# A change to a kernel

A Trainium2 kernel in raw Bass. Each change is traced through the code before it is run; then its result is given, and at the end why.

## The inputs

From the reference program:

~~~python
kernel_name = 'mk_recurrent_d1_jaxref_r8_937da6'
~~~

The reference program's inputs, by name, type and shape:

~~~text
L0_attn_x: float32 [8, 1024, 128]
L0_attn_x_proj_w: float32 [64, 128]
L0_attn_dt_proj_w: float32 [128, 32]
L0_attn_dt_proj_b: float32 [128]
L0_attn_A_log: float32 [128, 16]
L0_attn_D: float32 [128]
L0_attn_x_proj_b_w: float32 [64, 128]
L0_attn_dt_proj_b_w: float32 [128, 32]
L0_attn_dt_proj_b_b: float32 [128]
L0_attn_A_b_log: float32 [128, 16]
L0_attn_D_b: float32 [128]
L0_ffn_k0: bool [256, 512]
L0_ffn_k1: bool [512, 512]
L0_ffn_k2: bool [512, 128]
L0_ffn_s0: float32 []
L0_ffn_s1: float32 []
L0_ffn_s2: float32 []
~~~

## The kernel

This version passes the check below.

~~~python
from contextlib import ExitStack
import concourse.bass as bass
from concourse import mybir
F32 = mybir.dt.float32
F32R = mybir.dt.float32r
U8 = mybir.dt.uint8
ALU = mybir.AluOpType
ACT = mybir.ActivationFunctionType
AX = mybir.AxisListType
P = 128
BANK = 512
EPS = 1e-5
EXP_AND_LN = "natural_log_exp_and_others"
LOG_SLACK = 7e-8
def after(eng, sem, count):
    if isinstance(count, int) and count <= 0:
        return
    eng.wait_ge(sem, count)
def build_scan_and_gate(nc, x, x_proj, dt_proj, dt_bias, A_log, D_skip, k0, k1, k2, scales, out):
    NB, L, D = x.shape
    S = A_log[0].shape[1]
    R = dt_proj[0].shape[1]
    F = k0.shape[1]
    CH = P // S
    GROUPS = D // CH
    UNITS = 2 * GROUPS
    HALVES = L // BANK
    TILES = L // P
    TH = TILES // HALVES
    FM = F // P
    QUADS = 4
    Q = P // QUADS
    PER_Q = GROUPS // QUADS
    NH = 8
    NCG = 8
    ND = 4
    AHEAD = 2
    NU = 4
    LEAD = 9
    assert D == P and F == BANK and HALVES == 2 and GROUPS == 16
    assert NB > 2 and UNITS % NCG == 0 and UNITS % NH == 0
    def group(k):
        return PER_Q * (k % QUADS) + k // QUADS
    U = UNITS
    body = [
        (0, (9, 9, 9, 10), "net1", 2, 0), (0, (10, 10, 10, 10), "net1", 3, 0), (0, (11, 11, 12, 12), "net2", 0, 0),
        (0, (13,), "net0", 1, 1), (0, (14,), "net0", 0, 1), (0, (15,), "net0", 2, 1), (0, (16,), "net0", 3, 1),
        (1, (17,), "turn", 0, 0), (1, (17,), "turn", 0, 1), (1, (18,), "delta", 0, 0), (1, (18,), "delta", 0, 1),
        (0, (21, 21, 21, 21), "net1", 0, 1),
        (0, (22, 22, 22, 24), "net1", 1, 1), (0, (24, 24, 24, 24), "net1", 2, 1),
        (0, (25, 25, 25, 25), "net1", 3, 1), (1, (26,), "C", 0, 0), (1, (26,), "C", 0, 1),
        (0, (28, 28, 29, 29), "net2", 0, 1), (1, (29,), "net0", 0, 0), (1, (30,), "net0", 1, 0),
        (1, (31,), "net0", 2, 0), (1, (U + 1,), "net0", 3, 0), (1, (U + 2,), "delta", 1, 0),
        (1, (U + 2,), "delta", 1, 1), (1, (U + 3, U + 3, U + 3, U + 4), "net1", 0, 0), (1, (U + 5, U + 5, U + 5, U + 5), "net1", 1, 0), (0, (U + 6,), "store", 0, 0),
        (0, (U + 6,), "store", 0, 1), (1, (U + 8,), "C", 1, 0), (1, (U + 8,), "C", 1, 1)]
    AT = dict(
        u_1=9, statistics=9, aggregate=11, rough_rstd=12,
        inverse=13, normalise=14, exp_0=19, small_0=20, log_0=22,
        log1p_0=23, softplus_0=23, u_0=26, silu=30,
        exp_1=U + 3, small_1=U + 3, log_1=U + 5, log1p_1=U + 6,
        softplus_1=U + 6, skip_term=U + 6, gate_y=U + 3)
    start = [(1, tuple(min(u, UNITS - 2) for u in units) if step == "net0" else units, step, arg, half)
             for ahead, units, step, arg, half in body if ahead == 1]
    end = [step for step in body if step[0] == 0]
    SETUP = 3
    FIRST_CONSTANTS = 27
    with ExitStack() as ctx:
        def sb(name, shape, dt=F32):
            return ctx.enter_context(nc.sbuf_tensor(name, shape, dt))
        def sem(name):
            return ctx.enter_context(nc.semaphore(name))
        ident = sb("ident", [P, P])
        gather = sb("gather", [P, PER_Q, Q])
        gather_at = sb("gather_at", [P, CH])
        skip_diag = sb("skip_diag", [P, P])
        w0 = sb("w0", [P, F])
        w1 = sb("w1", [P, FM, F])
        w2 = sb("w2", [P, FM, D])
        xp_sb = sb("xp_sb", [R + 2 * S, 2, D])
        dt_sb = sb("dt_sb", [D, 2, R])
        dtT = sb("dtT", [R, 2, D])
        w_delta = sb("w_delta", [D, 2, D])
        w_B = sb("w_B", [D, 2, P])
        w_C = sb("w_C", [D, 2, P])
        neg_A = sb("neg_A", [P, 2, GROUPS])
        a_nat = sb("a_nat", [GROUPS, 2, P])
        a_sc = sb("a_sc", [GROUPS, 2, P])
        a_in = sb("a_in", [P, 2, GROUPS])
        bias_dt = sb("bias_dt", [D, 2])
        skips = sb("skips", [D, 3])
        s_in = sb("s_in", [P, 3])
        s_net = sb("s_net", [P, 3])
        eps = sb("eps", [P, 1])
        half_eps = sb("half_eps", [P, 1])
        x_in = sb("x_in", [P, TILES, D])
        x_res = sb("x_res", [P, TILES, D])
        xnT = sb("xnT", [D, L])
        stats = sb("stats", [P, TILES, 6])
        moments = sb("moments", [P, TILES, 2])
        rough = sb("rough", [P, TILES])
        square = sb("square", [P, TILES])
        half_var = sb("half_var", [P, TILES])
        neg_mean = sb("neg_mean", [P, TILES])
        one_and_half = sb("one_and_half", [P, TILES])
        rstd = sb("rstd", [P, TILES])
        shift = sb("shift", [P, TILES])
        h1 = sb("h1", [P, FM, BANK])
        h2 = sb("h2", [P, FM, BANK])
        gate = sb("gate", [D, L])
        ez = sb("ez", [D, L])
        small = sb("small", [D, L])
        delta = sb("delta", [D, L])
        delta_rows = nc.dram_tensor("delta_rows", [2, D, L], F32).ap()
        d_rep = sb("d_rep", [P, ND, L])
        pos = sb("pos", [D, L])
        u = sb("u", [D, 2, L])
        u_rows = nc.dram_tensor("u_rows", [2, D, L], F32).ap()
        u_rep = sb("u_rep", [P, NU, L])
        C_rep = [sb(f"C_rep{d}", [P, L]) for d in range(2)]
        h = sb("h", [P, NH, L])
        ch = sb("ch", [P, NCG, L])
        k_in = ch[:, NCG - 1, :].bitcast(U8)
        k1_in = k_in[:, 0:FM * F].rearrange("p (t n) -> p t n", n=F)
        k0_in = k_in[:, FM * F:(FM + 2) * F].rearrange("p (t n) -> p t n", n=F)
        k2_in = k_in[:, (FM + 2) * F:(FM + 2) * F + FM * D].rearrange("p (t n) -> p t n", n=D)
        decay = ctx.enter_context(nc.psum_tensor("decay", [P, HALVES, BANK], F32))
        B_rep = ctx.enter_context(nc.psum_tensor("B_rep", [P, L], F32))
        y = ctx.enter_context(nc.psum_tensor("y", [P, L], F32))
        work = [ctx.enter_context(nc.psum_tensor(f"work{n}", [P, BANK], F32)) for n in range(2)]
        proj_loaded = sem("proj_loaded")
        small_loaded = sem("small_loaded")
        nets_loaded = sem("nets_loaded")
        x_loaded = sem("x_loaded")
        moved = sem("moved")
        ident_zero = sem("ident_zero")
        ident_ready = sem("ident_ready")
        a_ordered = sem("a_ordered")
        gather_zero = sem("gather_zero")
        gather_summed = sem("gather_summed")
        gather_ready = sem("gather_ready")
        dve_step = sem("dve_step")
        act_step = sem("act_step")
        work_full = [sem(f"work_full{n}") for n in range(2)]
        setup_taken = [sem(f"setup_taken{n}") for n in range(2)]
        moments_ready = sem("moments_ready")
        stats_ready = sem("stats_ready")
        log_var_ready = sem("log_var_ready")
        rough_ready = sem("rough_ready")
        newton_step = sem("newton_step")
        xn_ready = sem("xn_ready")
        xnT_ready = sem("xnT_ready")
        z_taken = sem("z_taken")
        e_ready = sem("e_ready")
        ln_ready = sem("ln_ready")
        slope_ready = sem("slope_ready")
        small_ready = sem("small_ready")
        log1p_ready = sem("log1p_ready")
        delta_ready = sem("delta_ready")
        u_ready = sem("u_ready")
        delta_stored = sem("delta_stored")
        d_rep_loaded = [sem(f"d_rep_loaded{n}") for n in range(ND)]
        B_ready = sem("B_ready")
        C_ready = sem("C_ready")
        h1_ready = sem("h1_ready")
        h2_ready = sem("h2_ready")
        net_out = sem("net_out")
        gate_ready = sem("gate_ready")
        a_ready = [sem(f"a_ready{n}") for n in range(HALVES)]
        u_stored = sem("u_stored")
        u_rep_loaded = [sem(f"u_rep_loaded{n}") for n in range(NU)]
        bx_ready = sem("bx_ready")
        scanned = [sem(f"scanned{n}") for n in range(HALVES)]
        ch_ready = sem("ch_ready")
        summed = sem("summed")
        gated_ready = sem("gated_ready")
        out_ready = sem("out_ready")
        def cols(half):
            return slice(half * BANK, (half + 1) * BANK)
        def steps(s, k):
            half = k if s < GROUPS else HALVES - 1 - k
            return half, slice(half * BANK, (half + 1) * BANK)
        def taken(i, ahead, units, step, arg, half):
            b = i + ahead
            if step in ("net0", "net1"):
                return (h1_ready if step == "net0" else h2_ready), FM * (HALVES * b + half) + arg + 1
            if step in ("delta", "C"):
                return {"delta": z_taken, "C": C_ready}[step], HALVES * (2 * b + arg) + half + 1
            return {"turn": xnT_ready, "net2": net_out, "store": out_ready}[step], HALVES * b + half + 1
        class Section:
            def __init__(self, steps, first, per_batch=0):
                self.steps, self.first, self.per_batch = steps, first, per_batch
            def parts(self, unit, i):
                for p, (ahead, units, step, arg, half) in enumerate(self.steps):
                    for t, u in enumerate(units):
                        if u == unit:
                            yield i + ahead, step, arg, half, (self.first + p) % 2, p, t
            def results(self, unit, i):
                for p, (ahead, units, step, arg, half) in enumerate(self.steps):
                    if units[-1] == unit:
                        n = self.first + p
                        yield i + ahead, step, arg, half, n % 2, n // 2 + i * (self.per_batch // 2)
        assert len(body) % 2 == 0
        opening = Section(start, SETUP)
        looped = Section(body, SETUP + len(start), len(body))
        closing = Section(end, SETUP + len(start) + (NB - 1) * len(body))
        block = ctx.enter_context(nc.Block())
        @block.sync
        def _(sp):
            def load_x(b):
                after(sp, xnT_ready, HALVES * b)
                sp.dma_start(x_in[:], x[b].rearrange("(j p) d -> p j d", p=P)).then_inc(x_loaded, 16)
            def load_residual(b):
                after(sp, moved, 16 * (1 + HALVES) * b)
                sp.dma_start(x_res[:], x[b].rearrange("(j p) d -> p j d", p=P)).then_inc(moved, 16)
            def store_delta(b, d):
                after(sp, delta_ready, 2 * b + d + 1)
                sp.dma_start(delta_rows[d], delta[:]).then_inc(delta_stored, 16)
            def store_u(b, d):
                after(sp, u_ready, 2 * b + d + 1)
                sp.dma_start(u_rows[d], u[:, d, :]).then_inc(u_stored, 16)
            def spread_u(b, s):
                n = UNITS * b + s
                d, g = s // GROUPS, group(s % GROUPS)
                if s % GROUPS == 0:
                    after(sp, u_stored, 16 * (2 * b + d + 1))
                else:
                    after(sp, bx_ready, n - NU + (2 if s % GROUPS == GROUPS - 1 else 1))
                sp.dma_start(u_rep[:, s % NU, :],
                             u_rows[d, g * CH:(g + 1) * CH, :].unsqueeze(0).to_broadcast([S, CH, L]))\
                    .then_inc(u_rep_loaded[s % NU], 16)
            def spread_delta(b, s):
                n = UNITS * b + s
                d, g = s // GROUPS, group(s % GROUPS)
                if s % GROUPS == 0:
                    after(sp, delta_stored, 16 * (2 * b + d + 1))
                else:
                    after(sp, a_ready[HALVES - 1], n - ND + (2 if s % GROUPS == GROUPS - 1 else 1))
                sp.dma_start(d_rep[:, s % ND, :],
                             delta_rows[d, g * CH:(g + 1) * CH, :].unsqueeze(0).to_broadcast([S, CH, L]))\
                    .then_inc(d_rep_loaded[s % ND], 16)
            def store(b):
                for half in range(HALVES):
                    after(sp, out_ready, HALVES * b + half + 1)
                    sp.dma_start(out[b, half * BANK:(half + 1) * BANK, :].rearrange("(j p) d -> p j d", p=P),
                                 x_res[:, half * TH:(half + 1) * TH, :]).then_inc(moved, 16)
            load_x(0)
            for d in range(2):
                sp.dma_start(xp_sb[:, d, :], x_proj[d]).then_inc(proj_loaded, 16)
                sp.dma_start(dt_sb[:, d, :], dt_proj[d]).then_inc(proj_loaded, 16)
                sp.dma_start(a_nat[:, d, :], A_log[d].rearrange("(g c) s -> g (c s)", c=CH)).then_inc(proj_loaded, 16)
            for d in range(2):
                sp.dma_start(bias_dt[:, d:d + 1], dt_bias[d].rearrange("(p a) -> p a", a=1)).then_inc(small_loaded, 16)
                sp.dma_start(skips[:, d:d + 1], D_skip[d].rearrange("(p a) -> p a", a=1)).then_inc(small_loaded, 16)
            for n in range(3):
                sp.dma_start(s_in[:, n:n + 1], scales[n].partition_broadcast(P)).then_inc(small_loaded, 16)
            sp.dma_start(k0_in, k0.rearrange("(t p) n -> p t n", p=P)).then_inc(nets_loaded, 16)
            sp.dma_start(k1_in, k1.rearrange("(t p) n -> p t n", p=P)).then_inc(nets_loaded, 16)
            sp.dma_start(k2_in, k2.rearrange("(t p) n -> p t n", p=P)).then_inc(nets_loaded, 16)
            def units(i, now=True, following=True, more=True):
                for s in range(LEAD, UNITS + LEAD):
                    m = s + AHEAD
                    if (now and m < UNITS) or (following and m >= UNITS):
                        spread_delta(*((i, m) if m < UNITS else (i + 1, m - UNITS)))
                        spread_u(*((i, m) if m < UNITS else (i + 1, m - UNITS)))
                    if s == AT["u_1"] and now:
                        store_delta(i, 1)
                    if s == AT["u_1"] + 1 and now:
                        store_u(i, 1)
                    if s == AT["u_1"] + 3 and now:
                        load_residual(i)
                    if s == AT["normalise"] + 6 and following and more:
                        load_x(i + 2)
                    if s == AT["u_0"] and following:
                        store_delta(i + 1, 0)
                    if s == AT["u_0"] + 1 and following:
                        store_u(i + 1, 0)
                    if s == UNITS + 7 and now:
                        store(i)
            units(-1, now=False)
            with sp.Fori(0, NB - 2) as i:
                units(i)
            units(NB - 2, more=False)
            units(NB - 1, following=False)
            sp.wait_ge(moved, 16 * (1 + HALVES) * NB)
        @block.gpsimd
        def _(pool):
            pool.memset(ident[:], 0.0).then_inc(ident_zero, 1)
            pool.wait_ge(ident_zero, 1)
            pool.affine_select(out=ident[:], in_=ident[:], compare_op=ALU.not_equal, fill=1.0, base=0,
                               pattern=[[-1, P]], channel_multiplier=1).then_inc(ident_ready, 1)
            pool.memset(gather[:], 0.0).then_inc(gather_zero, 1)
            def inverse(b):
                after(pool, rough_ready, b + 1)
                pool.tensor_tensor(square[:], rough[:], rough[:], ALU.mult).then_inc(newton_step, 1)
                after(pool, newton_step, 5 * b + 1)
                pool.tensor_tensor(square[:], square[:], half_var[:], ALU.mult).then_inc(newton_step, 1)
                after(pool, newton_step, 5 * b + 2)
                pool.tensor_tensor(square[:], square[:], one_and_half[:], ALU.add).then_inc(newton_step, 1)
                after(pool, newton_step, 5 * b + 3)
                pool.tensor_tensor(rstd[:], square[:], rough[:], ALU.mult).then_inc(newton_step, 1)
                after(pool, newton_step, 5 * b + 4)
                pool.tensor_tensor(shift[:], neg_mean[:], rstd[:], ALU.mult).then_inc(newton_step, 1)
            def small_log1p(phase):
                after(pool, slope_ready, phase + 1)
                pool.tensor_tensor(small[:], small[:], ez[:], ALU.mult).then_inc(small_ready, 1)
            def softplus(b, d):
                after(pool, log1p_ready, 2 * b + d + 1)
                pool.tensor_tensor(delta[:], delta[:], pos[:], ALU.add).then_inc(delta_ready, 1)
            def times_C(b, s):
                n = UNITS * b + s
                after(pool, scanned[HALVES - 1], n + 1)
                after(pool, summed, UNITS // QUADS * b + (s - NCG) // QUADS + 1)
                if s % GROUPS == 0:
                    after(pool, C_ready, HALVES * (2 * b + s // GROUPS + 1))
                pool.tensor_tensor(ch[:, s % NCG, :], h[:, s % NH, :], C_rep[s // GROUPS][:], ALU.mult)\
                    .then_inc(ch_ready, 1)
            def units(i, first, last, now=True, following=True):
                for s in range(first, last):
                    if (now and s <= UNITS) or (following and s > UNITS):
                        times_C(*((i, s - 1) if s <= UNITS else (i + 1, s - 1 - UNITS)))
                    if s == AT["inverse"] and following:
                        inverse(i + 1)
                    if s == AT["small_0"] and following and now:
                        small_log1p(2 * (i + 1))
                    if s == AT["softplus_0"] and following and now:
                        softplus(i + 1, 0)
                    if s == AT["small_1"] and following:
                        small_log1p(2 * (i + 1) + 1)
                    if s == AT["softplus_1"] and following:
                        softplus(i + 1, 1)
            units(-1, LEAD, UNITS + LEAD, now=False)
            with pool.Fori(0, NB - 1) as i:
                units(i, LEAD, UNITS + LEAD)
            units(NB - 1, LEAD, UNITS + 1, following=False)
        @block.scalar
        def _(act):
            act.preload_act_table_set(EXP_AND_LN)
            def finish_constants():
                act.wait_ge(setup_taken[1], 1)
                act.activation(neg_A[:], a_in[:], ACT.Exp).then_inc(act_step, 1)
                act.wait_ge(act_step, 1)
                act.mul(neg_A[:], neg_A[:], -1.0).then_inc(act_step, 1)
                act.mul(s_net[:, 0:1], s_in[:, 0:1], 4.0).then_inc(act_step, 1)
                act.mul(s_net[:, 1:2], s_in[:, 1:2], 2.0).then_inc(act_step, 1)
                act.mul(s_net[:, 2:3], s_in[:, 2:3], 1.0).then_inc(act_step, 1)
                act.wait_ge(act_step, 5)
            def decay_half(b, s, k):
                n = UNITS * b + s
                g = group(s % GROUPS)
                after(act, d_rep_loaded[s % ND], 16 * (UNITS // ND * b + s // ND + 1))
                after(act, scanned[k], n)
                act.activation(decay[:, k, :], d_rep[:, s % ND, steps(s, k)[1]], ACT.Exp,
                               scale=neg_A[:, s // GROUPS, g:g + 1])\
                    .then_inc(a_ready[k], 1)
            def evacuate(b, step, arg, half, bank, use):
                after(act, work_full[bank], use + 1)
                src = work[bank]
                if step == "turn":
                    after(act, u_ready, 2 * b)
                    act.copy(xnT[:, cols(half)], src[:]).then_inc(xnT_ready, 1)
                elif step == "delta":
                    phase = 2 * b + arg
                    after(act, delta_ready, phase)
                    after(act, small_ready, phase)
                    act.activation(ez[:, cols(half)], src[:], ACT.Abs, bias=bias_dt[:, arg:arg + 1])
                    act.activation(pos[:, cols(half)], src[:], ACT.Relu, bias=bias_dt[:, arg:arg + 1])\
                        .then_inc(z_taken, 1)
                elif step == "C":
                    act.copy(C_rep[arg][:, cols(half)], src[:]).then_inc(C_ready, 1)
                elif step == "net0":
                    act.activation(h1[:, arg, :], src[:], ACT.Relu, scale=s_net[:, 0:1]).then_inc(h1_ready, 1)
                elif step == "net1":
                    act.activation(h2[:, arg, :], src[:], ACT.Relu, scale=s_net[:, 1:2]).then_inc(h2_ready, 1)
                elif step == "net2":
                    act.copy(gate[:, cols(half)], src[:]).then_inc(net_out, 1)
            def silu(b):
                after(act, net_out, HALVES * (b + 1))
                act.activation(gate[:], gate[:], ACT.Silu, scale=s_net[:, 2:3]).then_inc(gate_ready, 1)
                act.preload_act_table_set(EXP_AND_LN)
            def rough_rstd(b):
                after(act, moments_ready, b + 1)
                act.activation(rough[:], moments[:, :, 1], ACT.Ln, bias=eps[:, 0:1]).then_inc(log_var_ready, 1)
                after(act, log_var_ready, b + 1)
                act.activation(half_var[:], moments[:, :, 1], ACT.Identity, scale=-0.5, bias=half_eps[:, 0:1])
                act.activation(neg_mean[:], moments[:, :, 0], ACT.Identity, scale=-1.0)
                act.activation(rough[:], rough[:], ACT.Exp, scale=-0.5).then_inc(rough_ready, 1)
            def normalise(b):
                after(act, newton_step, 5 * (b + 1))
                for j in range(TILES):
                    last = act.activation(x_in[:, j, :], x_in[:, j, :], ACT.Identity, scale=rstd[:, j:j + 1],
                                          bias=shift[:, j:j + 1])
                last.then_inc(xn_ready, 1)
            def exp_of(phase):
                after(act, z_taken, HALVES * (phase + 1))
                act.activation(ez[:], ez[:], ACT.Exp, scale=-1.0).then_inc(e_ready, 1)
                after(act, e_ready, phase + 1)
                after(act, log1p_ready, phase)
                act.activation(small[:], ez[:], ACT.Identity, scale=-0.5, bias=1.0).then_inc(slope_ready, 1)
            def log_of(b, d):
                after(act, u_ready, 2 * b + d)
                after(act, delta_stored, 16 * (2 * b + d))
                act.activation(delta[:], ez[:], ACT.Ln, bias=1.0).then_inc(ln_ready, 1)
            def units(i, sec, first, last, now=True, following=True):
                for s in range(first, last):
                    if (now and s <= UNITS) or (following and s > UNITS):
                        decay_half(*((i, s - 1) if s <= UNITS else (i + 1, s - 1 - UNITS)), 1)
                    if (now and s < UNITS) or (following and s >= UNITS):
                        decay_half(*((i, s) if s < UNITS else (i + 1, s - UNITS)), 0)
                    for b, step, arg, half, bank, use in sec.results(s, i):
                        if step != "store":
                            evacuate(b, step, arg, half, bank, use)
                    if s == AT["silu"] and now:
                        silu(i)
                    if s == AT["rough_rstd"] and following:
                        rough_rstd(i + 1)
                        if not now:
                            act.wait_ge(small_loaded, 16 * 7)
                    if s == AT["normalise"] and following and now:
                        normalise(i + 1)
                    if s == AT["exp_0"] and following:
                        exp_of(2 * (i + 1))
                    if s == AT["log_0"] and following:
                        log_of(i + 1, 0)
                        if not now:
                            finish_constants()
                    if s == AT["exp_1"] and following:
                        exp_of(2 * (i + 1) + 1)
                    if s == AT["log_1"] and following:
                        log_of(i + 1, 1)
            units(-1, opening, LEAD, UNITS + LEAD, now=False)
            with act.Fori(0, NB - 1) as i:
                units(i, looped, LEAD, UNITS + LEAD)
            units(NB - 1, closing, LEAD, UNITS + LEAD, following=False)
        @block.vector
        def _(dve):
            dve.memset(half_eps[:], -0.5 * EPS)
            dve.memset(one_and_half[:], 1.5)
            dve.memset(eps[:], EPS).then_inc(dve_step, 1)
            dve.wait_ge(proj_loaded, 16 * 6)
            for d in range(2):
                last = dve.tensor_copy(a_sc[:, d, :].rearrange("g (s c) -> g s c", c=CH),
                                       a_nat[:, d, :].rearrange("g (c s) -> g s c", s=S))
            last.then_inc(a_ordered, 1)
            def statistics(b):
                after(dve, x_loaded, 16 * (b + 1))
                for j in range(TILES):
                    last = dve.bn_stats(stats[:, j, :], x_in[:, j, :])
                last.then_inc(stats_ready, 1)
            def aggregate():
                for j in range(TILES):
                    last = dve.bn_aggr(moments[:, j, :], stats[:, j, :])
                last.then_inc(moments_ready, 1)
            def prepare_projections():
                dve.wait_ge(work_full[0], 1)
                for d in range(2):
                    for w, at in ((w_B, R), (w_C, R + S)):
                        src = work[0][:, d * (R + 2 * S) + at:d * (R + 2 * S) + at + S]
                        last = dve.tensor_copy(w[:, d, :].rearrange("p (s c) -> p s c", c=CH),
                                               src.unsqueeze(2).to_broadcast([D, S, CH]))
                last.then_inc(setup_taken[0], 1)
                dve.wait_ge(work_full[1], 1)
                dve.tensor_copy(a_in[:].rearrange("p d g -> p (d g)"), work[1][:, 2 * D:2 * D + 2 * GROUPS])
                dve.tensor_copy(dtT[:].rearrange("r d m -> r (d m)"), work[1][0:R, 0:2 * D])\
                    .then_inc(setup_taken[1], 1)
            def normalise_first():
                dve.wait_ge(newton_step, 5)
                for j in range(TILES):
                    last = dve.tensor_scalar(x_in[:, j, :], x_in[:, j, :], rstd[:, j:j + 1], shift[:, j:j + 1],
                                             ALU.mult, ALU.add)
                last.then_inc(xn_ready, 1)
            def finish_weights():
                dve.wait_ge(work_full[0], 2)
                dve.tensor_copy(w_delta[:].rearrange("r d m -> r (d m)"), work[0][:, 0:2 * D])\
                    .then_inc(setup_taken[0], 1)
                dve.wait_ge(nets_loaded, 16 * 3)
                dve.tensor_tensor(w0[:], k0_in[:, 0, :], k0_in[:, 1, :], ALU.subtract).then_inc(dve_step, 1)
                dve.tensor_scalar(w1[:], k1_in, 2.0, -1.0, ALU.mult, ALU.add).then_inc(dve_step, 1)
                dve.tensor_scalar(w2[:], k2_in, 2.0, -1.0, ALU.mult, ALU.add).then_inc(dve_step, 1)
                dve.wait_ge(small_loaded, 16 * 7)
                dve.tensor_tensor(skips[:, 2:3], skips[:, 0:1], skips[:, 1:2], ALU.add).then_inc(dve_step, 1)
                dve.wait_ge(ident_ready, 1)
                dve.wait_ge(dve_step, 5)
                dve.tensor_scalar(skip_diag[:], ident[:], skips[:, 2:3], None, ALU.mult).then_inc(dve_step, 1)
                dve.tensor_reduce(gather_at[:], ident[:].rearrange("p (s c) -> p c s", c=CH), AX.X, ALU.add)\
                    .then_inc(gather_summed, 1)
                dve.wait_ge(gather_zero, 1)
                dve.wait_ge(gather_summed, 1)
                for r in range(PER_Q):
                    last = dve.tensor_copy(gather[:, r, r * CH:(r + 1) * CH], gather_at[:])
                last.then_inc(gather_ready, 1)
            def first_softplus():
                dve.wait_ge(slope_ready, 1)
                dve.tensor_tensor(small[:], small[:], ez[:], ALU.mult).then_inc(small_ready, 1)
                log1p(0, 0)
                dve.wait_ge(log1p_ready, 1)
                dve.tensor_tensor(delta[:], delta[:], pos[:], ALU.add).then_inc(delta_ready, 1)
            def log1p(b, d):
                after(dve, ln_ready, 2 * b + d + 1)
                after(dve, small_ready, 2 * b + d + 1)
                dve.scalar_tensor_tensor(out=delta[:], in0=delta[:], scalar=-LOG_SLACK, in1=small[:],
                                         op0=ALU.add, op1=ALU.max).then_inc(log1p_ready, 1)
            def delta_times_x(b, d):
                after(dve, delta_ready, 2 * b + d + 1)
                after(dve, xnT_ready, HALVES * (b + 1))
                dve.tensor_tensor(u[:, d, :], delta[:], xnT[:], ALU.mult).then_inc(u_ready, 1)
            def input_term(b, s):
                n = UNITS * b + s
                after(dve, u_rep_loaded[s % NU], 16 * (UNITS // NU * b + s // NU + 1))
                if s % GROUPS == 0:
                    after(dve, B_ready, 2 * b + s // GROUPS + 1)
                after(dve, ch_ready, n - NH + 1)
                dve.tensor_tensor(h[:, s % NH, :], u_rep[:, s % NU, :], B_rep[:], ALU.mult).then_inc(bx_ready, 1)
            def scan(b, s, k):
                n = UNITS * b + s
                half, t = steps(s, k)
                into = h[:, s % NH, t]
                a = decay[:, k, :]
                if s >= GROUPS:
                    into, a = h[:, s % NH, (half + 1) * BANK - 1:(half * BANK or None) and half * BANK - 1:-1], \
                        decay[:, k, ::-1]
                after(dve, a_ready[k], n + 1)
                if k == 0:
                    after(dve, bx_ready, n + 1)
                    initial = 0.0
                else:
                    after(dve, scanned[0], n + 1)
                    edge = BANK - 1 if s < GROUPS else BANK
                    initial = h[:, s % NH, edge:edge + 1]
                dve.tensor_tensor_scan(into, a, into, initial, ALU.mult, ALU.add).then_inc(scanned[k], 1)
            def gate_y(b):
                after(dve, summed, UNITS // QUADS * (b + 1))
                after(dve, gate_ready, b + 1)
                dve.tensor_tensor(gate[:], y[:], gate[:], ALU.mult).then_inc(gated_ready, 1)
            def add_residual(b, half, bank, use):
                after(dve, work_full[bank], use + 1)
                after(dve, moved, 16 * (1 + HALVES) * b + 16)
                dve.tensor_tensor(x_res[:, half * TH:(half + 1) * TH, :],
                                  work[bank][:].rearrange("p (j d) -> p j d", d=D),
                                  x_res[:, half * TH:(half + 1) * TH, :], ALU.add).then_inc(out_ready, 1)
            def units(i, sec, first, last, now=True, following=True):
                for s in range(first, last):
                    if s == AT["aggregate"] and following:
                        after(dve, stats_ready, i + 2)
                        after(dve, xn_ready, i + 1)
                    if (now and s < UNITS) or (following and s >= UNITS):
                        input_term(*((i, s) if s < UNITS else (i + 1, s - UNITS)))
                    if (now and s <= UNITS) or (following and s > UNITS):
                        scan(*((i, s - 1) if s <= UNITS else (i + 1, s - 1 - UNITS)), 1)
                    if (now and s < UNITS) or (following and s >= UNITS):
                        scan(*((i, s) if s < UNITS else (i + 1, s - UNITS)), 0)
                    if s == AT["statistics"] and following:
                        statistics(i + 1)
                    if s == AT["aggregate"] and following:
                        aggregate()
                        if not now:
                            prepare_projections()
                    if s == AT["inverse"] and not now:
                        normalise_first()
                        finish_weights()
                    if s == AT["log1p_0"] and following:
                        if now:
                            log1p(i + 1, 0)
                        else:
                            first_softplus()
                    if s == AT["u_0"] and following:
                        delta_times_x(i + 1, 0)
                    if s == AT["log1p_1"] and following:
                        log1p(i + 1, 1)
                    if s == AT["u_1"] and now:
                        delta_times_x(i, 1)
                    if s == AT["gate_y"] and now:
                        gate_y(i)
                    for b, step, arg, half, bank, use in sec.results(s, i):
                        if step == "store":
                            add_residual(b, half, bank, use)
            units(-1, opening, LEAD, UNITS + LEAD, now=False)
            with dve.Fori(0, NB - 1) as i:
                units(i, looped, LEAD, UNITS + LEAD)
            units(NB - 1, closing, LEAD, UNITS + LEAD, following=False)
        @block.tensor
        def _(pe):
            pe.wait_ge(proj_loaded, 16 * 6)
            pe.wait_ge(ident_ready, 1)
            pe.wait_ge(a_ordered, 1)
            W = R + 2 * S
            for d in range(2):
                last = pe.transpose(work[0][:, d * W:(d + 1) * W], xp_sb[:, d, :], ident[0:W, 0:W])
            last.then_inc(work_full[0], 1)
            for d in range(2):
                last = pe.transpose(work[1][0:R, d * D:(d + 1) * D], dt_sb[:, d, :], ident[:])
            for d in range(2):
                last = pe.transpose(work[1][:, 2 * D + d * GROUPS:2 * D + (d + 1) * GROUPS],
                                    a_sc[:, d, :], ident[0:GROUPS, 0:GROUPS])
            last.then_inc(work_full[1], 1)
            pe.wait_ge(setup_taken[0], 1)
            pe.wait_ge(setup_taken[1], 1)
            for d in range(2):
                last = pe.matmul(work[0][:, d * D:(d + 1) * D], xp_sb[0:R, d, :], dtT[:, d, :],
                                 start=True, stop=True)
            last.then_inc(work_full[0], 1)
            def replicate_B(b, d):
                after(pe, xnT_ready, HALVES * (b + 1))
                after(pe, bx_ready, UNITS * b + GROUPS * d)
                for half in range(HALVES):
                    last = pe.matmul(B_rep[:, cols(half)], w_B[:, d, :], xnT[:, cols(half)], start=True, stop=True)
                last.then_inc(B_ready, 1)
            def sum_states(b, s):
                n = UNITS * b + s
                after(pe, ch_ready, n + 1)
                for half in range(HALVES):
                    for q in range(QUADS):
                        last = pe.matmul(y[q * Q:(q + 1) * Q, cols(half)], gather[:, (s % GROUPS) // QUADS, :],
                                         ch[:, (s - QUADS + 1 + q) % NCG, cols(half)], start=False,
                                         stop=(s == UNITS - 1), skip_group_check=True)
                last.then_inc(summed, 1)
            def skip_term(b):
                after(pe, gated_ready, b)
                for half in range(HALVES):
                    pe.matmul(y[:, cols(half)], skip_diag[:], xnT[:, cols(half)], start=True, stop=False,
                              skip_group_check=True)
            def bank_free(sec, i, p):
                if p >= 2:
                    after(pe, *taken(i, *sec.steps[p - 2]))
                elif sec is opening:
                    after(pe, setup_taken[(SETUP + p) % 2], 1 + p)
                else:
                    after(pe, *taken(i - 1, *body[p - 2]))
            def background(b, step, arg, half, bank, t):
                dst = work[bank]
                if step == "turn":
                    if half == 0:
                        after(pe, xn_ready, b + 1)
                    for j in range(TH):
                        last = pe.transpose(dst[:, j * P:(j + 1) * P], x_in[:, half * TH + j, :], ident[:])
                elif step in ("delta", "C"):
                    if step == "delta" and arg == 0 and half == 0:
                        after(pe, xnT_ready, HALVES * (b + 1))
                    w = {"delta": w_delta, "C": w_C}[step]
                    last = pe.matmul(dst[:], w[:, arg, :], xnT[:, cols(half)], start=True, stop=True)
                elif step == "net0":
                    last = pe.matmul(dst[:], w0[:, arg * P:(arg + 1) * P], xnT[:, cols(half)],
                                     start=True, stop=True)
                elif step == "net1":
                    if arg == 0:
                        after(pe, h1_ready, FM * (HALVES * b + half) + t + 1)
                    last = pe.matmul(dst[:], w1[:, t, arg * P:(arg + 1) * P], h1[:, t, :],
                                     start=(t == 0), stop=(t == FM - 1))
                    if t < FM - 1:
                        return
                elif step == "net2":
                    if t == 0:
                        after(pe, h2_ready, FM * (HALVES * b + half + 1))
                    last = pe.matmul(dst[:], w2[:, t, :], h2[:, t, :], start=(t == 0), stop=(t == FM - 1))
                    if t < FM - 1:
                        return
                elif step == "store":
                    after(pe, gated_ready, b + 1)
                    for j in range(TH):
                        at = (half * TH + j) * P
                        last = pe.transpose(dst[:, j * P:(j + 1) * P], gate[:, at:at + P], ident[:])
                last.then_inc(work_full[bank], 1)
            def units(i, sec, first, last, now=True, following=True):
                for s in range(first, last):
                    if s == GROUPS and now:
                        replicate_B(i, 1)
                    if s == UNITS and following:
                        replicate_B(i + 1, 0)
                    if s % QUADS == 3 and (now and s - 4 < UNITS or following and s - 4 >= UNITS):
                        sum_states(*((i, s - 4) if s - 4 < UNITS else (i + 1, s - 4 - UNITS)))
                    if s == AT["skip_term"] and following:
                        skip_term(i + 1)
                    if s == FIRST_CONSTANTS and not now:
                        pe.wait_ge(dve_step, 6)
                        pe.wait_ge(gather_ready, 1)
                    for b, step, arg, half, bank, p, t in sec.parts(s, i):
                        if t == 0:
                            bank_free(sec, i, p)
                        background(b, step, arg, half, bank, t)
            units(-1, opening, LEAD, UNITS + LEAD, now=False)
            with pe.Fori(0, NB - 1) as i:
                units(i, looped, LEAD, UNITS + LEAD)
            units(NB - 1, closing, LEAD, UNITS + LEAD, following=False)
_PAIRS = ("x_proj", "dt_proj", "dt_bias", "A_log", "D_skip")
def kernel(**inputs):
    import numpy as np
    import concourse.bacc as bacc
    from concourse.bass_utils import run_bass_kernel_spmd
    a = {k: np.ascontiguousarray(v) for k, v in inputs.items()}
    arrays = {
        "x": a["L0_attn_x"],
        "x_proj0": a["L0_attn_x_proj_w"], "x_proj1": a["L0_attn_x_proj_b_w"],
        "dt_proj0": a["L0_attn_dt_proj_w"], "dt_proj1": a["L0_attn_dt_proj_b_w"],
        "dt_bias0": a["L0_attn_dt_proj_b"], "dt_bias1": a["L0_attn_dt_proj_b_b"],
        "A_log0": a["L0_attn_A_log"], "A_log1": a["L0_attn_A_b_log"],
        "D_skip0": a["L0_attn_D"], "D_skip1": a["L0_attn_D_b"],
        "k0": a["L0_ffn_k0"], "k1": a["L0_ffn_k1"],
        "k2": a["L0_ffn_k2"],
        "s0": a["L0_ffn_s0"].reshape(1, 1), "s1": a["L0_ffn_s1"].reshape(1, 1),
        "s2": a["L0_ffn_s2"].reshape(1, 1),
    }
    nc = bacc.Bacc("TRN2", target_bir_lowering=False, num_devices=1)
    ap = {n: nc.dram_tensor(f"in_{n}", v.shape, mybir.dt.from_np(v.dtype), kind="ExternalInput").ap()
          for n, v in arrays.items()}
    out = nc.dram_tensor("out", a["L0_attn_x"].shape, F32, kind="ExternalOutput").ap()
    pairs = [[ap[n + "0"], ap[n + "1"]] for n in _PAIRS]
    build_scan_and_gate(nc, ap["x"], *pairs, ap["k0"], ap["k1"], ap["k2"], [ap["s0"], ap["s1"], ap["s2"]], out)
    r = run_bass_kernel_spmd(nc, [{f"in_{n}": v for n, v in arrays.items()}], core_ids=[0])
    return r.results[0]["out"]
~~~

## The check

Each version is built for the chip and then run in the instruction-level simulator with its race detector on. The run must end, and the outputs must be finite and agree with the reference within bounds. A version can fail by a data race, a semaphore race, a deadlock, NaN or inf, wrong values, a read of memory that it has not written, or a refusal by the build. The simulator fills memory that was never written with NaN and refuses most reads of bytes that still belong to an earlier tile.

## Change 1, to the kernel above

~~~diff
--- before.py
+++ after.py
@@ -35,7 +35,7 @@
     NCG = 8
     ND = 4
     AHEAD = 2
-    NU = 4
+    PORT = 4
     LEAD = 9
     assert D == P and F == BANK and HALVES == 2 and GROUPS == 16
     assert NB > 2 and UNITS % NCG == 0 and UNITS % NH == 0
@@ -110,12 +110,10 @@
         ez = sb("ez", [D, L])
         small = sb("small", [D, L])
         delta = sb("delta", [D, L])
-        delta_rows = nc.dram_tensor("delta_rows", [2, D, L], F32).ap()
-        d_rep = sb("d_rep", [P, ND, L])
+        rows = nc.dram_tensor("rows", [2, D, 2, L], F32).ap()
+        rep = sb("rep", [P, ND, 2, L])
         pos = sb("pos", [D, L])
         u = sb("u", [D, 2, L])
-        u_rows = nc.dram_tensor("u_rows", [2, D, L], F32).ap()
-        u_rep = sb("u_rep", [P, NU, L])
         C_rep = [sb(f"C_rep{d}", [P, L]) for d in range(2)]
         h = sb("h", [P, NH, L])
         ch = sb("ch", [P, NCG, L])
@@ -158,7 +156,7 @@
         delta_ready = sem("delta_ready")
         u_ready = sem("u_ready")
         delta_stored = sem("delta_stored")
-        d_rep_loaded = [sem(f"d_rep_loaded{n}") for n in range(ND)]
+        rep_loaded = [sem(f"rep_loaded{n}") for n in range(ND)]
         B_ready = sem("B_ready")
         C_ready = sem("C_ready")
         h1_ready = sem("h1_ready")
@@ -167,7 +165,6 @@
         gate_ready = sem("gate_ready")
         a_ready = [sem(f"a_ready{n}") for n in range(HALVES)]
         u_stored = sem("u_stored")
-        u_rep_loaded = [sem(f"u_rep_loaded{n}") for n in range(NU)]
         bx_ready = sem("bx_ready")
         scanned = [sem(f"scanned{n}") for n in range(HALVES)]
         ch_ready = sem("ch_ready")
@@ -214,30 +211,26 @@
                 sp.dma_start(x_res[:], x[b].rearrange("(j p) d -> p j d", p=P)).then_inc(moved, 16)
             def store_delta(b, d):
                 after(sp, delta_ready, 2 * b + d + 1)
-                sp.dma_start(delta_rows[d], delta[:]).then_inc(delta_stored, 16)
+                sp.dma_start(rows[d, :, 0, :], delta[:]).then_inc(delta_stored, 16)
             def store_u(b, d):
                 after(sp, u_ready, 2 * b + d + 1)
-                sp.dma_start(u_rows[d], u[:, d, :]).then_inc(u_stored, 16)
-            def spread_u(b, s):
+                sp.dma_start(rows[d, :, 1, :], u[:, d, :]).then_inc(u_stored, 16)
+            def spread_rows(b, s):
                 n = UNITS * b + s
                 d, g = s // GROUPS, group(s % GROUPS)
-                if s % GROUPS == 0:
-                    after(sp, u_stored, 16 * (2 * b + d + 1))
-                else:
-                    after(sp, bx_ready, n - NU + (2 if s % GROUPS == GROUPS - 1 else 1))
-                sp.dma_start(u_rep[:, s % NU, :],
-                             u_rows[d, g * CH:(g + 1) * CH, :].unsqueeze(0).to_broadcast([S, CH, L]))\
-                    .then_inc(u_rep_loaded[s % NU], 16)
-            def spread_delta(b, s):
-                n = UNITS * b + s
-                d, g = s // GROUPS, group(s % GROUPS)
-                if s % GROUPS == 0:
-                    after(sp, delta_stored, 16 * (2 * b + d + 1))
-                else:
-                    after(sp, a_ready[HALVES - 1], n - ND + (2 if s % GROUPS == GROUPS - 1 else 1))
-                sp.dma_start(d_rep[:, s % ND, :],
-                             delta_rows[d, g * CH:(g + 1) * CH, :].unsqueeze(0).to_broadcast([S, CH, L]))\
-                    .then_inc(d_rep_loaded[s % ND], 16)
+                ahead = 2 if s % GROUPS == GROUPS - 1 else 1
+                for r in range(PORT):
+                    if r == 0 and s % GROUPS == 0:
+                        after(sp, u_stored, 16 * (2 * b + d + 1))
+                    elif r == 0:
+                        after(sp, a_ready[HALVES - 1], n - ND + ahead)
+                    elif r == 1 and s % GROUPS == 0:
+                        after(sp, delta_stored, 16 * (2 * b + d + 1))
+                    elif r == PORT - 1:
+                        after(sp, bx_ready, n - ND + 2)
+                    sp.dma_start(rep[r:P:PORT, s % ND, :, :],
+                                 rows[d, g * CH + r:(g + 1) * CH:PORT, :, :].unsqueeze(0)
+                                 .to_broadcast([S, CH // PORT, 2, L])).then_inc(rep_loaded[s % ND], 16)
             def store(b):
                 for half in range(HALVES):
                     after(sp, out_ready, HALVES * b + half + 1)
@@ -260,8 +253,7 @@
                 for s in range(LEAD, UNITS + LEAD):
                     m = s + AHEAD
                     if (now and m < UNITS) or (following and m >= UNITS):
-                        spread_delta(*((i, m) if m < UNITS else (i + 1, m - UNITS)))
-                        spread_u(*((i, m) if m < UNITS else (i + 1, m - UNITS)))
+                        spread_rows(*((i, m) if m < UNITS else (i + 1, m - UNITS)))
                     if s == AT["u_1"] and now:
                         store_delta(i, 1)
                     if s == AT["u_1"] + 1 and now:
@@ -347,9 +339,9 @@
             def decay_half(b, s, k):
                 n = UNITS * b + s
                 g = group(s % GROUPS)
-                after(act, d_rep_loaded[s % ND], 16 * (UNITS // ND * b + s // ND + 1))
+                after(act, rep_loaded[s % ND], 16 * PORT * (UNITS // ND * b + s // ND + 1))
                 after(act, scanned[k], n)
-                act.activation(decay[:, k, :], d_rep[:, s % ND, steps(s, k)[1]], ACT.Exp,
+                act.activation(decay[:, k, :], rep[:, s % ND, 0, steps(s, k)[1]], ACT.Exp,
                                scale=neg_A[:, s // GROUPS, g:g + 1])\
                     .then_inc(a_ready[k], 1)
             def evacuate(b, step, arg, half, bank, use):
@@ -505,11 +497,11 @@
                 dve.tensor_tensor(u[:, d, :], delta[:], xnT[:], ALU.mult).then_inc(u_ready, 1)
             def input_term(b, s):
                 n = UNITS * b + s
-                after(dve, u_rep_loaded[s % NU], 16 * (UNITS // NU * b + s // NU + 1))
+                after(dve, rep_loaded[s % ND], 16 * PORT * (UNITS // ND * b + s // ND + 1))
                 if s % GROUPS == 0:
                     after(dve, B_ready, 2 * b + s // GROUPS + 1)
                 after(dve, ch_ready, n - NH + 1)
-                dve.tensor_tensor(h[:, s % NH, :], u_rep[:, s % NU, :], B_rep[:], ALU.mult).then_inc(bx_ready, 1)
+                dve.tensor_tensor(h[:, s % NH, :], rep[:, s % ND, 1, :], B_rep[:], ALU.mult).then_inc(bx_ready, 1)
             def scan(b, s, k):
                 n = UNITS * b + s
                 half, t = steps(s, k)
~~~

### Trace

1. Inventory of the hunks, in order.
- `NU = 4` goes and `PORT = 4` comes; `ND` stays 4.
- `delta_rows` and `u_rows` become one DRAM tensor `rows` [2, D, 2, L]. `d_rep` and `u_rep` become `rep` [P, ND, 2, L].
- `d_rep_loaded` becomes `rep_loaded`, and `u_rep_loaded` is dropped.
- `store_delta` writes `rows[d, :, 0, :]` and `store_u` writes `rows[d, :, 1, :]`.
- `spread_rows` replaces both spreads. It issues four DMAs per unit, with waits scattered over r = 0, 1 and 3.
- `units` on sync calls `spread_rows` once per step.
- `decay_half` waits for `16 * PORT * (...)` and reads `rep[:, slot, 0, ...]`.
- `input_term` waits for the same count and reads `rep[:, slot, 1, :]`.

2. Space and names. With L = 1024, each old ring held 4·1024·4 = 16384 bytes per partition. `rep` holds 4·2·1024·4 = 32768, which is the same sum. No printed line still uses `NU`, `d_rep`, `u_rep` or their semaphores.

3. Do the strided partitions match the rows? GROUPS = 16 and D = 128 give CH = 8 and S = 16. Partition p carries row p % 8. For r = 1 the destination is partitions 1, 5, 9, ..., 125, which is 32 of them. The source is rows g·8+1 and g·8+5, repeated 16 times, giving c = 1, 5, 1, 5, and so on. The shapes are [32, 2, 1024] and [16, 2, 2, 1024], each 65536 elements. The partition step stays in dim 0 of the destination as written. Over r = 0..3 all 128 partitions are written once, with delta in plane 0 and u in plane 1.

4. Counts. Four DMAs of 16 give 64 per unit and slot. UNITS // ND = 8, so unit s = 0 of b = 0 waits for 64, s = 4 waits for 128, and b = 1, s = 0 waits for 64·9 = 576. A wait for the full total cannot be met by a partial set of the four, provided the next round on the slot starts only after the readers' waits. That is step 5.

5. Can the r = 0..2 copies overwrite a slot whose u plane is still being read, since the `bx_ready` wait sits at r = 3? Take unit n = 9, slot 1, last used by unit 5. At r = 0, `after(sp, a_ready[HALVES - 1], n - ND + ahead)` waits for 6, so `decay_half` of unit 5, k = 1 is complete. That activation waited for `scanned[1]` ≥ 5, meaning the second scan of unit 4. In the Vector queue, `input_term` of unit 5 is issued ahead of `scan` of unit 4, k = 1. The Trainium skill's PSUM page gives Vector a strict FIFO queue, and program order places the read before that scan. The kernel's completion signals use the same property in `last.then_inc`. The read of plane 1 is therefore behind the a_ready wait, and both `decay_half` reads of plane 0 are too. This suspicion is closed by `after(act, scanned[k], n)`.

6. Units with s % 16 == 0 carry no a_ready wait. For n = 16, the preceding unit 15 waited at r = 0 with ahead = 2, so a_ready[1] ≥ 13, which covers unit 12, the former user of slot 0. At r = 3 unit 15 also waited for bx_ready ≥ 13. Slot reuse is covered.

7. Does the stronger `bx_ready` count of n - 2 lock anything? The spread of n = 16 is issued at s = 14 and needs bx_ready ≥ 14, which is `input_term` of unit 13, loaded by the spread at s = 11. In the opening, n = 3 needs 1, from unit 0, whose spread is already out. For unit 0 of the next batch (n = 32, s = 30) the count is 30, from unit 29, spread at s = 27. The stores at s = 9, 10, 26 and 27 depend on Vector and Pool work that precedes those steps. No cycle shows.

8. Now the data read from DRAM at a direction's first unit. Every copy, r = 0 included, reads `rows[d, ..., :, :]`, so it takes both the delta plane and the u plane. At s % 16 == 0 the lines are:
- r = 0: `after(sp, u_stored, 16 * (2 * b + d + 1))`, then a DMA.
- r = 1: `after(sp, delta_stored, 16 * (2 * b + d + 1))`, then a DMA.

For r = 0 the u plane is guarded, but the delta plane's wait comes only after the r = 0 DMA has been issued. The old `spread_delta` waited for `delta_stored` before its own first copy. Is the delta store finished by some other path?

9. Candidate path one: the store queue. For b = 0, d = 0, `store_delta(0, 0)` is issued at s = 26 and `store_u(0, 0)` at s = 27, both from sync. `u_stored` ≥ 16 shows that the u write landed. The Trainium skill's DMA page states that completion is not FIFO per issuing engine, and that a DMA reading what an earlier one wrote must wait on that first DMA's semaphore. The page does describe the semaphore write as strongly ordered behind earlier writes of the same SDMA engine, and both stores have 128 partitions. Yet its rule for authors still requires the first DMA's own semaphore. Issue order is therefore no sufficient ground here.

10. Candidate path two: a transitive wait. `u_ready` follows `delta_times_x`, which waits for `delta_ready` and `xnT_ready`, not for `delta_stored`. Besides sync, only `log_of` waits for `delta_stored`, with 16·(2b + d), which covers earlier phases only. For (0, 0) the count is 0, so it is skipped. Sync's intervening spreads in the opening start with unit 0 itself at s = 30, so no wait lies between.

11. A middle trip: b = 1, d = 1. The delta store is issued at s = 9, the u store at s = 10, and unit 16 is spread at s = 14. Its r = 0 waits u_stored ≥ 64, while delta_stored ≥ 64 comes at r = 1. The spreads between (units 12 to 15) wait on a_ready and bx_ready of units up to about 13, all of direction 0. `log_of(2, 0)`, the next wait for that delta store, comes at s = 22. The last batch has the same shape. The r = 0 copy reads rows g·8 and g·8+4 of plane 0 with nothing ordering it after the write.

12. Are stores over old readings safe? `store_delta(i, 1)` at s = 9 follows the spread of unit 11, whose a_ready wait of n - 3 shows that all the previous batch's units were loaded. That write-after-read is closed.

13. Weighing. Partition order, counts, slot reuse and progress all hold. One place stays open: at s % 16 == 0, the r = 0 copy reads the delta plane before the `delta_stored` wait placed at r = 1. It recurs twice per batch. In time the store will often have landed, so values would probably be right; a detector that follows semaphores should flag the unordered DRAM write and read. The remaining doubt is whether the detector credits order between stores of one queue. The forecast is a data race.

Verdict before the run: it fails with a data race (chance of passing: 24 in 100).

### Result

The version passed the check. It also gave the right result on a Trainium2 chip.

## Why change 1 passed

A near version failed with a data race:

~~~text
RaceCondition: Single-core race (core 0)
WRITE(rep) without proper synchronization with prior op READ(rep) which is DVE instruction #51, but this WRITE is only synchronized with DVE instructions through #50. The current op is SDMA packets on HWDGE queue of SP (qSPDynamicHW) engines 0,1,2,3,4,5,6,7,8,9,10,11,12,13,14,15 (#36 on engine 0).
Prior Instruction I-1877 : DVE TensorTensor wait:S[B_ready]>=1 out=[dt.float32@h_set:[[8192, 128], [1, 1024]]] in=[dt.float32@rep_set+1024:[[8192, 128], [1, 1024]], dt.float32@B_rep_set:[[1024, 128], [1, 1024]]] op=AluOpType.mult  update:S[bx_ready]++1
[cut]
~~~

From that version to this one:

~~~diff
--- before.py
+++ after.py
@@ -227,4 +227,6 @@
                     elif r == 1 and s % GROUPS == 0:
                         after(sp, delta_stored, 16 * (2 * b + d + 1))
+                    elif r == PORT - 1:
+                        after(sp, bx_ready, n - ND + 2)
                     sp.dma_start(rep[r:P:PORT, s % ND, :, :],
                                  rows[d, g * CH + r:(g + 1) * CH:PORT, :, :].unsqueeze(0)
~~~

The narrowest place is the reuse of slot 0 by unit 4. Its r = 0 wait, `after(sp, a_ready[HALVES - 1], n - ND + ahead)`, asks for 1. That is unit 0's second decay, whose own `after(act, scanned[k], n)` has n = 0 and returns at once, so it proves nothing about Vector's read of the u plane. The order comes from `after(sp, bx_ready, n - ND + 2)`: at unit 3 it asks for 1, so unit 0's `input_term` is finished before unit 4's first copy.

The near version lacks that wait. The message names the read: `rep_set+1024` (slot 0, plane 1), into h slot 0, waiting `B_ready>=1`. That is unit 0's `input_term`. Counting Vector's printed instructions from one puts it at 51 and `delta_times_x` at 50, as far as `u_stored` orders. The write is likely unit 4's.

The delta plane is ordered too. Both stores have 128 partitions, so both use all 16 SDMA engines. The skill's DMA page says the semaphore increment lands only after every earlier write from that engine, so a full `u_stored` covers the earlier delta store. The chip run agrees, without proving every timing.

The trace in hindsight. Step 9 went wrong. It recalled that the semaphore write is "strongly ordered behind earlier writes of the same SDMA engine", then concluded "Issue order is therefore no sufficient ground here". The ground is not issue order: `u_stored` is waited for in full, both stores use the same 16 engines, and `store_delta` precedes `store_u` on sync. The page's advice to wait on the first DMA's own semaphore was taken as the only possible ordering. Steps 11 and 13 carry the error on.

Step 5 closed slot reuse with `after(act, scanned[k], n)` after trying only n = 9. At n = 4 the former user is unit 0, and `if isinstance(count, int) and count <= 0` drops that wait. The line that closes it is unit 3's `bx_ready` wait; step 6 used its like only for n = 16. The second place the trace weighed, slot reuse, is sound in this version. The recounted semaphore totals hold.

To carry over. When two loads are merged under one wait, test slot reuse at the first unit, where `after` drops counts of zero. When a later HWDGE store's full semaphore stands for an earlier store of the same queue, check that the earlier one used only SDMA engines that the later one also uses, before it.
